# A change to a kernel

A Trainium2 kernel in raw Bass. Each change is traced through the code before it is run; then its result is given, and at the end why.

## The inputs

The reference program's inputs, by name, type and shape:

~~~text
L0_attn_x: float32 [4, 1024, 128]
L0_attn_w_q: float32 [128, 128]
L0_attn_w_k: float32 [128, 128]
L0_attn_w_v: float32 [128, 128]
L0_attn_w_o: float32 [128, 128]
L0_ffn_Wqkv: float32 [6, 128, 3072]
L0_ffn_q_scale: float32 [6, 64]
L0_ffn_k_scale: float32 [6, 64]
L0_ffn_Wo: float32 [6, 1024, 128]
L0_ffn_ln_g: float32 [6, 128]
L0_ffn_ln_b: float32 [6, 128]
L0_ffn_W1: float32 [6, 128, 682]
L0_ffn_b1: float32 [6, 682]
L0_ffn_W2: float32 [6, 341, 128]
L0_ffn_b2: float32 [6, 128]
~~~

## The kernel

This version passes the check below. Parts that the changes do not touch are left out, as marked.

~~~python
import numpy as np
import concourse.bass as bass
from concourse import mybir
from contextlib import ExitStack
F32 = mybir.dt.float32
BF16 = mybir.dt.bfloat16
ACT = mybir.ActivationFunctionType
ALU = mybir.AluOpType
AX = mybir.AxisListType
B, S, D = 4, 1024, 128
P = 128
T = S // P
CH = 512
C = S // CH
HA, DA = 16, 8
SCALE_A = 1.0 / float(np.sqrt(DA))
TERMS_Q = [0, 0, 1, 1, 0, 2]
TERMS_K = [0, 1, 0, 1, 2, 0]
SHIFT_ROW = 96
EPS = 1e-5
L, HB, DB, WIN = 6, 16, 64, 32
NP = HB // 2
SPAN = P + WIN
DI = 341
NJ = 3
DIP = NJ * P
HALF = DB
EXP_LN_SET = "natural_log_exp_and_others"
CONSTS = 4 * P + 3 * SPAN
ITEMS = 14
DVE_ITEMS = (0, 1, 2, 3, 4, 5, 6, 7, 10, 11, 12, 13)
ACT_ITEMS = (0, 2, 4, 6, 8, 9)
ND, NA = len(DVE_ITEMS), len(ACT_ITEMS)
def upto(items, n):
    return sum(i <= n for i in items)
def branch_a(nc, x, wA, cA, ident_d, causal_d, o_scr, xnt_scr, part_scr, m_scr):
    with ExitStack() as ctx:
        sb = lambda n, s, d=F32: ctx.enter_context(nc.sbuf_tensor(n, s, d))
        ps = lambda n: ctx.enter_context(nc.psum_tensor(n, [P, S], F32))
        sem = lambda n: ctx.enter_context(nc.semaphore(n))
# ... lines 41 to 46 left out
        sq = sb("a_sq", [P, T, D])
# ... lines 48 to 58 left out
        negm = sb("a_negm", [P, HA * T])
# ... lines 60 to 64 left out
        rec = sb("a_rec", [64, 2, CH])
# ... lines 66 to 81 left out
        scored, exped, masked, summed = sem("a_scored"), sem("a_exped"), sem("a_masked"), sem("a_summed")
        vh_ready, recd = sem("a_vh_ready"), sem("a_recd")
# ... lines 84 to 86 left out
        NDMA_STACK = 16 * 2 * len(TERMS_Q)
# ... lines 88 to 208 left out
        def _(act):
            with act.Fori(0, B) as b:
                act.wait_ge(ln, 1 + 7 * b + 6)
                nc.scalar.activation(std[:, :], var[:, :], ACT.Sqrt).then_inc(std_done, 1)
                nc.scalar.preload_act_table_set("exp_and_others")
                for part in range(3):
                    for side in range(2):
                        if part == 0:
                            act.wait_ge(parts_out, 1 + 32 * b)
                        act.wait_ge(rotated, 6 * b + 2 * part + side + 1)
                        nc.scalar.activation(parts[:, side, part, :], rest[:, side, :], ACT.Copy).then_inc(split, 1)
                act.wait_ge(v_proj, b + 1)
                nc.scalar.activation(v[:, :, :], banks[0][:, :].rearrange("p (t d) -> p t d", t=T), ACT.Copy).then_inc(v_ready, 1)
                with act.Fori(0, HA) as h:
                    g = b * HA + h
                    for kt in range(T):
                        act.wait_ge(scored, 8 * g + kt + 1)
                        if kt >= 4:
                            act.wait_ge(summed, 1 + 8 * g + kt - 3)
                        nc.scalar.activation(prob[:, kt % 4, :], banks[kt % 2][:, :], ACT.Exp, scale=SCALE_A).then_inc(exped, 1)
# ... lines 229 to 306 left out
def branch_b(nc, x, w_pair, w_oB, w_1, w_2, par_d, cB, cM, w_oA, xnt_scr, o_scr, out):
    with ExitStack() as ctx:
        sb = lambda n, s, d=F32: ctx.enter_context(nc.sbuf_tensor(n, s, d))
        ps = lambda n: ctx.enter_context(nc.psum_tensor(n, [P, S], F32))
        sem = lambda n: ctx.enter_context(nc.semaphore(n))
# ... lines 312 to 314 left out
        ident, pairsum, mean_w = (consts[:, i * P:(i + 1) * P] for i in range(3))
        cmask = consts[:, 3 * P:3 * P + 3 * SPAN].rearrange("p (m n) -> p m n", m=3)
        mask = sb("mask", [P, 3, 2, SPAN], BF16)
        identb = sb("identb", [P, P], BF16)
# ... lines 319 to 323 left out
        scales, par = sb("scales", [P, 4]), sb("par", [P, 9])
        xa, xb = sb("xa", [P, S + 1]), sb("xb", [P, S + 1])
        rcos, rsin, rsum = (sb(n, [P, 4, CH]) for n in ("rcos", "rsin", "rsum"))
        sq, ssq, lnss, rinv = (sb(n, [P, 4, CH]) for n in ("sq", "ssq", "lnss", "rinv"))
        qp = sb("qp", [P, 2, S + WIN])
        kk = sb("kk", [P, S])
        qpb = sb("qpb", [P, 2, S + WIN], BF16)
        kb = sb("kb", [P, WIN + S], BF16)
        negm = sb("negm", [P, T, 2])
        dm = sb("dm", [P, 2, S + WIN], BF16)
        va = sb("va", [P, T, 2, P])
        prob = sb("prob", [P, T, 2, SPAN])
        rec, ot = sb("rec", [P, CH]), sb("ot", [P, S])
        xcen, xsq, lnvar, rstd, xm, xnn = (t[:, 0:C, :].rearrange("p c n -> p (c n)")
                                           for t in (rcos, sq, lnss, rinv, rsin, rsum))
        gate, hid = sb("gate", [P, 2, CH]), sb("hid", [P, NJ, S])
        xtok, oa, yout = sb("xtok", [P, T, D]), sb("oa", [P, S]), sb("yout", [P, T, D])
        epsc = sb("epsc", [P, 2])
        pq, pS, po, py = (ps(n) for n in ("pq", "pS", "po", "py"))
        bank = lambda t, i: t[:, i * CH:(i + 1) * CH]
        const_in, base_in, woa_in = sem("const_in"), sem("base_in"), sem("woa_in")
        pool_init, dve_init = sem("pool_init"), sem("dve_init")
        wqk_in, wv_in, wo_in, ffw_in = sem("wqk_in"), sem("wv_in"), sem("wo_in"), sem("ffw_in")
        scales_in, xs_in, xtok_in, oa_in = sem("scales_in"), sem("xs_in"), sem("xtok_in"), sem("oa_in")
        table_ready = sem("table_ready")
        filled = sem("filled")
        dve_read, act_read = sem("dve_read"), sem("act_read")
        rot_sum = sem("rot_sum")
        ln_done, rinv_ready = sem("ln_done"), sem("rinv_ready")
        qk_ready = sem("qk_ready")
        bf_ready = sem("bf_ready")
        guard, negm_ready, diag_ready = sem("guard"), sem("negm_ready"), sem("diag_ready")
        scored, exped, valued = sem("scored"), sem("exped"), sem("valued")
        recd, o_ready, wo_done = sem("recd"), sem("o_ready"), sem("wo_done")
        xa_ready, xb_ready = sem("xa_ready"), sem("xb_ready")
        f_mean, f_cen, f_sq, f_var = sem("f_mean"), sem("f_cen"), sem("f_sq"), sem("f_var")
        f_ln, f_rstd, f_xm, f_xn = sem("f_ln"), sem("f_rstd"), sem("f_xm"), sem("f_xn")
        f_up, f_gate, f_hid, f_down = sem("f_up"), sem("f_gate"), sem("f_hid"), sem("f_down")
        straight, fin, fin_sum, out_saved = sem("straight"), sem("fin"), sem("fin_sum"), sem("out_saved")
        block = ctx.enter_context(nc.Block())
        proj_bank = lambda n: bank((pq, pS, po)[n % 6 // 2], n % 2)
        QK_BLOCKS = [(0, 0, 64), (1, 64, 128)]
        def units(eng, first, middle, last, before, after, batch_start, batch_end):
            with eng.Fori(0, B) as b:
                batch_start(b)
                with eng.Fori(0, L) as l:
                    f = b * L + l
                    before(b, l, f)
                    first(f, f * NP, l)
                    with eng.Fori(1, NP) as i:
                        middle(f, f * NP + i, l, i)
                    last(f, f * NP + NP, l)
                    after(b, l, f)
                batch_end(b)
        @block.sync
        def _(sp):
            for started in (out_saved,):
                sp.nop().then_inc(started, 1)
            sp.dma_start(consts[:, :], cM).then_inc(const_in, 16)
            sp.dma_start(base[:, :, :], cB).then_inc(base_in, 16)
            sp.dma_start(wo_a[:, :], w_oA).then_inc(woa_in, 16)
            with sp.Fori(0, B) as b:
                sp.wait_ge(fin, 1 + b)
                for lo, hi, off in ((0, 64, 0), (64, 128, 1)):
                    sp.dma_start(xa[lo:hi, off:off + S], xnt_scr[b, lo:hi, :]).then_inc(xs_in, 16)
                sp.dma_start(oa[:, :], o_scr[b]).then_inc(oa_in, 16)
                sp.wait_ge(fin_sum, 1 + b)
                sp.dma_start(xtok[:, :, :], x[b].rearrange("(t p) d -> p t d", p=P)).then_inc(xtok_in, 16)
                with sp.Fori(0, L) as l:
                    f = b * L + l
                    u = f * NP
                    sp.wait_ge(wo_done, 1 + u)
                    sp.dma_start(wqk[:, :], w_pair[l * NP, :, 0:4 * P]).then_inc(wqk_in, 16)
                    sp.dma_start(wv[:, :], w_pair[l * NP, :, 4 * P:5 * P]).then_inc(wv_in, 16)
                    sp.dma_start(wo[:, :], w_oB[l * NP]).then_inc(wo_in, 16)
                    sp.wait_ge(table_ready, 1 + 4 * f)
                    sp.dma_start(scales[:, :], par_d[l, :, 0:4]).then_inc(scales_in, 16)
                    sp.wait_ge(filled, 1 + ITEMS * u + 8)
                    sp.dma_start(wqk[:, :], w_pair[l * NP + 1, :, 0:4 * P]).then_inc(wqk_in, 16)
                    sp.wait_ge(xa_ready, 1 + f)
                    sp.dma_start(par[:, :], par_d[l, :, 4:13]).then_inc(ffw_in, 16)
                    sp.dma_start(w1[:, :], w_1[l]).then_inc(ffw_in, 16)
                    sp.dma_start(w2[:, :, :], w_2[l].rearrange("(j p) d -> p j d", p=P)).then_inc(ffw_in, 16)
                    with sp.Fori(1, NP - 1) as i:
                        sp.wait_ge(filled, 1 + ITEMS * (u + i - 1) + 10)
                        sp.dma_start(wv[:, :], w_pair[l * NP + i, :, 4 * P:5 * P]).then_inc(wv_in, 16)
                        sp.wait_ge(filled, 1 + ITEMS * (u + i) + 8)
                        sp.dma_start(wqk[:, :], w_pair[l * NP + i + 1, :, 0:4 * P]).then_inc(wqk_in, 16)
                        sp.wait_ge(wo_done, 1 + u + i)
                        sp.dma_start(wo[:, :], w_oB[l * NP + i]).then_inc(wo_in, 16)
                    sp.wait_ge(filled, 1 + ITEMS * (u + NP - 2) + 10)
                    sp.dma_start(wv[:, :], w_pair[l * NP + NP - 1, :, 4 * P:5 * P]).then_inc(wv_in, 16)
                    sp.wait_ge(wo_done, 1 + u + NP - 1)
                    sp.dma_start(wo[:, :], w_oB[l * NP + NP - 1]).then_inc(wo_in, 16)
                sp.wait_ge(fin_sum, 1 + b + 1)
                sp.dma_start(out[b].rearrange("(t p) d -> p t d", p=P), yout[:, :, :]).then_inc(out_saved, 16)
            sp.wait_ge(out_saved, 1 + 16 * B)
        @block.gpsimd
        def _(pool):
            for started in (qk_ready, rot_sum,):
                pool.nop().then_inc(started, 1)
            for t in (qp, qpb, dm):
                nc.gpsimd.memset(t[:, :, :], 0.0)
            nc.gpsimd.memset(kb[:, 0:WIN], 0.0)
            nc.gpsimd.memset(va[:, :, :, :], 1.0)
            nc.gpsimd.memset(onesb[:, :], 1.0)
            nc.gpsimd.memset(epsc[:, 0:1], EPS)
            nc.gpsimd.memset(epsc[:, 1:2], 12.0 * float(np.log(2.0)))
            nc.gpsimd.memset(zerob[:, :], 0.0).then_inc(pool_init, 1)
            pool.wait_ge(pool_init, 1)
            def add_rotated(u):
                for j in range(4):
                    pool.wait_ge(dve_read, 1 + ND * u + 2 * j + 2)
                    if j == 0:
                        pool.wait_ge(qk_ready, 1 + 6 * u)
                    nc.gpsimd.tensor_tensor(rsum[:, j, :], rcos[:, j, :], rsin[:, j, :], ALU.add).then_inc(rot_sum, 1)
            def diagonals(v):
                pool.wait_ge(negm_ready, T * v + T)
                pool.wait_ge(dve_init, 1)
                for h in range(2):
                    nc.gpsimd.tensor_tensor(dm[:, h, 0:S].rearrange("p (t n) -> p t n", t=T),
                                            identb[:, :].rearrange("p (o n) -> p o n", o=1).broadcast_to([P, T, P]),
                                            negm[:, :, h:h + 1].broadcast_to([P, T, P]), ALU.mult).then_inc(diag_ready, 1)
            def normalise(u, after_scores):
                for j in range(4):
                    pool.wait_ge(rinv_ready, 4 * u + j + 1)
                    if j == 0:
                        pool.wait_ge(rot_sum, 1 + 4 * u + 4)
                        if after_scores:
                            pool.wait_ge(scored, T * u)
                    c = j // 2
                    if j % 2 == 0:
                        for h, lo, hi in QK_BLOCKS:
                            pool.wait_ge(qk_ready, 1 + 6 * u + 3 * c + h)
                            nc.gpsimd.tensor_tensor(qp[lo:hi, h, c * CH:(c + 1) * CH], rsum[lo:hi, j, :],
                                                    rinv[lo:hi, j, :], ALU.mult).then_inc(qk_ready, 1)
                    else:
                        pool.wait_ge(qk_ready, 1 + 6 * u + 3 * c + 2)
                        nc.gpsimd.tensor_tensor(kk[:, c * CH:(c + 1) * CH], rsum[:, j, :], rinv[:, j, :],
                                                ALU.mult).then_inc(qk_ready, 1)
            def first(f, u, l):
                add_rotated(u)
                normalise(u, True)
            def middle(f, u, l, i):
                add_rotated(u)
                diagonals(u - 1)
                normalise(u, True)
            none = lambda b: None
            units(pool, first, middle, lambda f, u, l: diagonals(u - 1), lambda b, l, f: None, lambda b, l, f: None, none, none)
        @block.vector
        def _(dve):
            for started in (fin_sum, xa_ready, dve_read, o_ready,):
                dve.nop().then_inc(started, 1)
            dve.wait_ge(const_in, 16)
            nc.vector.memset(xa[64:128, 0:1], 0.0)
# ... lines 479 to 482 left out
            def rotate(u, start):
                if start is not None:
                    dve.wait_ge(table_ready, 1 + 4 * start + 4)
                dve.wait_ge(rot_sum, 1 + 4 * u)
                for n in range(8):
                    dve.wait_ge(filled, 1 + ITEMS * u + n + 1)
                    c, k = n // 4, n % 4
                    dst = (rcos, rsin)[k % 2][:, 2 * c + k // 2, :]
                    nc.vector.tensor_tensor(dst, proj_bank(n), table[:, k, c * CH:(c + 1) * CH],
                                            ALU.mult).then_inc(dve_read, 1)
            def maxima(v):
                for qt in range(T):
                    dve.wait_ge(guard, T * v + qt + 1)
                    nc.vector.tensor_reduce(negm[:, qt, :], bank(pS, qt % 2)[:, 0:2 * SPAN].rearrange("p (h n) -> p h n", h=2),
                                            axis=AX.X, op=ALU.max, negate=True).then_inc(negm_ready, 1)
            def divide(v):
                for half, src in ((0, pq), (1, po)):
                    dve.wait_ge(valued, 2 * v + half + 1)
                    dve.wait_ge(o_ready, 1 + 2 * v + half)
                    nc.vector.reciprocal(rec[0:64, :], src[64:128, 0:CH])
                    nc.vector.reciprocal(rec[64:128, :], src[0:64, CH:2 * CH]).then_inc(recd, 1)
                    dve.wait_ge(recd, 2 * v + half + 1)
                    cols = slice(half * CH, (half + 1) * CH)
                    nc.vector.tensor_tensor(ot[0:64, cols], src[0:64, 0:CH], rec[0:64, :], ALU.mult)
                    nc.vector.tensor_tensor(ot[64:128, cols], src[64:128, CH:2 * CH], rec[64:128, :],
                                            ALU.mult).then_inc(o_ready, 1)
            def clamp(u):
                for j in range(4):
                    dve.wait_ge(filled, 1 + ITEMS * u + 10 + j + 1)
                    nc.vector.tensor_scalar(ssq[:, j, :], bank(pq, j % 2), 1e-24, None, ALU.max).then_inc(dve_read, 1)
            def first(f, u, l):
                rotate(u, f)
                clamp(u)
            def middle(f, u, l, i):
                rotate(u, None)
                maxima(u - 1)
                divide(u - 1)
                clamp(u)
            def last(f, u, l):
                maxima(u - 1)
                divide(u - 1)
            def after(b, l, f):
                dve.wait_ge(wo_done, 1 + NP * f + NP)
                for c in range(C):
                    for lo, hi, off in ((0, 64, 0), (64, 128, 1)):
# ... lines 528 to 553 left out
            def batch_end(b):
# ... lines 555 to 561 left out
                nc.vector.tensor_tensor(yout[:, :, :], pq[:, :].rearrange("p (t d) -> p t d", t=T), xtok[:, :, :],
                                        ALU.add).then_inc(fin_sum, 1)
            units(dve, first, middle, last, lambda b, l, f: None, after, lambda b: None, batch_end)
        @block.scalar
        def _(act):
            for started in (table_ready,):
                act.nop().then_inc(started, 1)
            act.wait_ge(pool_init, 1)
            def squares(u, js):
                for j in js:
                    n = (0, 2, 4, 6)[j]
                    act.wait_ge(dve_read, 1 + ND * u + n + 1)
                    nc.scalar.activation(sq[:, j, :], proj_bank(n), ACT.Square).then_inc(act_read, 1)
            def round_qk(v):
                act.wait_ge(qk_ready, 1 + 6 * v + 6)
                nc.scalar.activation(kb[:, WIN:WIN + S], kk[:, :], ACT.Copy).then_inc(bf_ready, 1)
                nc.scalar.activation(qpb[:, :, 0:S], qp[:, :, 0:S], ACT.Copy).then_inc(bf_ready, 1)
            def exps(v):
                for kt in range(T):
                    act.wait_ge(scored, T * v + kt + 1)
                    nc.scalar.activation(prob[:, kt, :, :], bank(pS, kt % 2)[:, 0:2 * SPAN].rearrange("p (h n) -> p h n", h=2),
                                         ACT.Exp).then_inc(exped, 1)
            def values_norms(u):
                for n in range(2):
                    act.wait_ge(filled, 1 + ITEMS * u + 8 + n + 1)
                    src = bank(pq, n).rearrange("p (t h d) -> p t h d", t=4, h=2)
                    for h in range(2):
                        ins = nc.scalar.activation(va[:, 4 * n:4 * n + 4, h, h * 64:h * 64 + 64], src[:, :, h, :], ACT.Copy)
                    ins.then_inc(act_read, 1)
                for j in range(4):
                    act.wait_ge(dve_read, 1 + ND * u + 8 + j + 1)
                    nc.scalar.activation(lnss[:, j, :], ssq[:, j, :], ACT.Ln, scale=2.0 ** 24).then_inc(ln_done, 1)
                for j in range(4):
                    act.wait_ge(ln_done, 4 * u + j + 1)
                    if j == 0:
                        act.wait_ge(qk_ready, 1 + 6 * u)
                    nc.scalar.activation(rinv[:, j, :], lnss[:, j, :], ACT.Exp, scale=-0.5,
                                         bias=epsc[:, 1:2]).then_inc(rinv_ready, 1)
            def first(f, u, l):
                squares(u, range(4))
                values_norms(u)
            def middle(f, u, l, i):
                squares(u, (0, 1))
                round_qk(u - 1)
                squares(u, (2, 3))
                exps(u - 1)
                values_norms(u)
            def last(f, u, l):
                round_qk(u - 1)
                exps(u - 1)
            def after(b, l, f):
                for c in range(C):
                    act.wait_ge(f_cen, C * f + c + 1)
                    nc.scalar.activation(xsq[:, c * CH:(c + 1) * CH], xcen[:, c * CH:(c + 1) * CH], ACT.Square).then_inc(f_sq, 1)
                for c in range(C):
                    act.wait_ge(f_var, C * f + c + 1)
                    nc.scalar.activation(lnvar[:, c * CH:(c + 1) * CH], bank(pS, c), ACT.Ln, bias=epsc[:, 0:1]).then_inc(f_ln, 1)
                for c in range(C):
                    act.wait_ge(f_ln, C * f + c + 1)
                    nc.scalar.activation(rstd[:, c * CH:(c + 1) * CH], lnvar[:, c * CH:(c + 1) * CH], ACT.Exp,
                                         scale=-0.5).then_inc(f_rstd, 1)
                for c in range(C):
                    act.wait_ge(f_xm, C * f + c + 1)
                    if c == 0:
                        act.wait_ge(ffw_in, 48 * f + 48)
                    nc.scalar.activation(xnn[:, c * CH:(c + 1) * CH], xm[:, c * CH:(c + 1) * CH], ACT.Identity,
                                         scale=par[:, 0:1], bias=par[:, 1:2]).then_inc(f_xn, 1)
                for n in range(C * NJ):
                    j = n % NJ
                    act.wait_ge(f_up, C * NJ * f + n + 1)
                    nc.scalar.activation(gate[:, n % 2, :], (pq, pS)[n % 2][:, CH:2 * CH], ACT.Gelu,
                                         bias=par[:, 5 + j:6 + j]).then_inc(f_gate, 1)
            def before(b, l, f):
                nc.scalar.preload_act_table_set(EXP_LN_SET)
                act.wait_ge(base_in, 16)
                act.wait_ge(scales_in, 16 * f + 16)
                act.wait_ge(dve_read, 1 + ND * NP * f)
                for k in range(4):
                    nc.scalar.activation(table[:, k, :], base[:, k, :], ACT.Copy, scale=scales[:, k:k + 1]).then_inc(table_ready, 1)
            units(act, first, middle, last, before, after, lambda b: None, lambda b: None)
        @block.tensor
        def _(pe):
            for started in (fin, filled, wo_done,):
                pe.nop().then_inc(started, 1)
            pe.wait_ge(pool_init, 1)
            pe.wait_ge(dve_init, 1)
            pe.wait_ge(const_in, 16)
            pe.wait_ge(woa_in, 16)
            def project_qk(u):
                pe.wait_ge(wqk_in, 16 * u + 16)
                pe.wait_ge(dve_read, 1 + ND * u)
                for n in range(8):
                    if n >= 6:
                        pe.wait_ge(dve_read, 1 + ND * u + upto(DVE_ITEMS, n - 6))
                        pe.wait_ge(act_read, NA * u + upto(ACT_ITEMS, n - 6))
                    c, k = n // 4, n % 4
                    nc.tensor.matmul(proj_bank(n), wqk[:, k * P:(k + 1) * P], xa[:, c * CH:(c + 1) * CH],
                                     start=True, stop=True).then_inc(filled, 1)
            def project_v_and_norms(u, pq_free):
                pe.wait_ge(wv_in, 16 * u + 16)
                pq_free()
                for n in range(2):
                    for t in range(4):
                        tt = 4 * n + t
                        last = nc.tensor.matmul(bank(pq, n)[:, t * P:(t + 1) * P], xa[:, tt * P:(tt + 1) * P], wv[:, :],
                                                start=True, stop=True)
                    last.then_inc(filled, 1)
                for j in range(4):
                    n = 10 + j
                    pe.wait_ge(act_read, NA * u + upto(ACT_ITEMS, n - 2))
                    pe.wait_ge(dve_read, 1 + ND * u + upto(DVE_ITEMS, n - 2))
                    nc.tensor.matmul(bank(pq, j % 2), pairsum, sq[:, j, :], start=True, stop=True).then_inc(filled, 1)
            def attend(v, pq_free):
                pe.wait_ge(bf_ready, 2 * v + 2)
                pq_free()
                for qt in range(T):
                    if qt >= 2:
                        pe.wait_ge(negm_ready, T * v + qt - 1)
                    dst = bank(pS, qt % 2)
                    for h in range(2):
                        nc.tensor.matmul(dst[:, h * SPAN:(h + 1) * SPAN], qpb[:, h, qt * P:(qt + 1) * P],
                                         kb[:, qt * P:qt * P + SPAN], start=(h == 0), stop=False, skip_group_check=True)
                    nc.tensor.matmul(dst[:, 0:2 * SPAN], identb[:, :], mask[:, 2 if qt == 0 else 1, :, :],
                                     start=False, stop=True, skip_group_check=True).then_inc(guard, 1)
                def score(kt):
                    if kt < 2:
                        pe.wait_ge(negm_ready, T * v + T - 1 + kt)
                    else:
                        pe.wait_ge(exped, T * v + kt - 1)
                    dst = bank(pS, kt % 2)[:, 0:2 * SPAN]
                    nc.tensor.matmul(dst, kk[:, kt * P:(kt + 1) * P], qp[:, :, kt * P:kt * P + SPAN],
                                     start=True, stop=False)
                    nc.tensor.matmul(dst, identb[:, :], mask[:, 0, :, :], start=False, stop=False)
                    if kt == 0:
                        pe.wait_ge(diag_ready, 2 * v + 2)
                    nc.tensor.matmul(dst, onesb[:, :], dm[:, :, kt * P:kt * P + SPAN], start=False,
                                     stop=True).then_inc(scored, 1)
                def values(kt):
                    pe.wait_ge(exped, T * v + kt + 1)
                    if kt == 0:
                        pe.wait_ge(act_read, NA * v + NA)
                    if kt == 3:
                        pe.wait_ge(o_ready, 1 + 2 * v)
                    for half, dst in ((0, pq), (1, po)):
                        lo, hi = max(kt * P, half * CH), min(kt * P + SPAN, (half + 1) * CH)
# ... lines 707 to 719 left out
            def project_out(v):
                pe.wait_ge(o_ready, 1 + 2 * v + 2)
                pe.wait_ge(wo_in, 16 * v + 16)
                for c in range(C):
                    last = nc.tensor.matmul(bank(py, c), wo[:, :], ot[:, c * CH:(c + 1) * CH], start=False, stop=False,
                                            skip_group_check=True)
                last.then_inc(wo_done, 1)
            def batch_start(b):
                pass
# ... lines 729 to 736 left out
                                     stop=False, skip_group_check=True)
            def first(f, u, l):
                project_qk(u)
                project_v_and_norms(u, lambda: (pe.wait_ge(dve_read, 1 + ND * u + 8), pe.wait_ge(act_read, NA * u + 4)))
            def middle(f, u, l, i):
                v = u - 1
                project_qk(u)
                attend(v, lambda: (pe.wait_ge(dve_read, 1 + ND * u + 8), pe.wait_ge(act_read, NA * u + 4)))
                project_v_and_norms(u, lambda: pe.wait_ge(o_ready, 1 + 2 * v + 1))
                project_out(v)
            def last(f, u, l):
                attend(u - 1, lambda: pe.wait_ge(dve_read, 1 + ND * u))
                project_out(u - 1)
            def after(b, l, f):
                pe.wait_ge(xb_ready, f + 1)
                for c in range(C):
                    nc.tensor.matmul(bank(pq, c), mean_w, xb[:, c * CH:(c + 1) * CH], start=True, stop=True).then_inc(f_mean, 1)
                for c in range(C):
                    pe.wait_ge(f_sq, C * f + c + 1)
                    nc.tensor.matmul(bank(pS, c), mean_w, xsq[:, c * CH:(c + 1) * CH], start=True, stop=True).then_inc(f_var, 1)
                pe.wait_ge(f_xn, C * f + C)
                pe.wait_ge(ffw_in, 48 * f + 48)
                for n in range(C * NJ):
                    c, j = n // NJ, n % NJ
                    if n >= 2:
                        pe.wait_ge(f_hid, C * NJ * f + n - 1)
                    for k in range(2):
                        last = nc.tensor.matmul((pq, pS)[n % 2][:, k * CH:(k + 1) * CH],
                                                w1[:, k * DIP + j * P:k * DIP + (j + 1) * P],
                                                xnn[:, c * CH:(c + 1) * CH], start=True, stop=True)
                    last.then_inc(f_up, 1)
                for c in range(C):
                    pe.wait_ge(f_hid, C * NJ * f + (c + 1) * NJ)
                    for j in range(NJ):
                        last = nc.tensor.matmul(bank(py, c), w2[:, j, :], hid[:, j, c * CH:(c + 1) * CH],
                                                start=(j == 0), stop=(j == NJ - 1))
                    last.then_inc(f_down, 1)
# ... lines 774 to 784 left out
def build(nc, a, out):
    o_scr = nc.dram_tensor("o_scr", (B, D, S), F32).ap()
    xnt_scr = nc.dram_tensor("xnt_scr", (B, D, S), F32).ap()
    part_scr = nc.dram_tensor("part_scr", (2, 3, D, S), BF16).ap()
    m_scr = nc.dram_tensor("m_scr", (P, P), BF16).ap()
# ... lines 790 to 792 left out
def position_constants():
# ... lines 794 to 799 left out
    cA = np.stack([np.tile(np.cos(ang)[:, d // 2].T, (HA, 1)),
                   np.tile((np.sin(ang)[:, d // 2] * sign).T, (HA, 1))], 1).astype(f)
    half = np.arange(0, DB, 2, dtype=f)
# ... lines 803 to 811 left out
    cB = np.stack([np.tile(x.T, (2, 1)) for x in tabs], 1).astype(f)
# ... lines 813 to 816 left out
    first = np.where(n < WIN, off, by_query)
# ... lines 818 to 821 left out
def lay_out(i):
# ... lines 823 to 826 left out
    W = np.asarray(i["L0_ffn_Wqkv"]).reshape(L, D, 3, NP, 2, DB)
# ... lines 828 to 838 left out
    cols = lambda s: np.pad(s, ((0, 0), (0, DIP - DI))).reshape(L, NJ, P).transpose(0, 2, 1)
    par = c(np.concatenate([two(qs), two(qs[:, rot]), two(ks), two(ks[:, rot]),
                            np.asarray(i["L0_ffn_ln_g"])[:, :, None], np.asarray(i["L0_ffn_ln_b"])[:, :, None],
                            cols(b1[:, :DI]), cols(b1[:, DI:]), np.asarray(i["L0_ffn_b2"])[:, :, None]], 2))
    cA, cB, cM = position_constants()
    return {"x": c(np.asarray(i["L0_attn_x"])), "wA": wA, "w_oA": c(np.asarray(i["L0_attn_w_o"]).T), "w_pair": w_pair,
            "w_oB": w_oB, "w_1": w_1, "w_2": w_2, "par": par, "cA": cA, "cB": cB, "cM": cM}
def kernel(**inputs):
# ... lines 847 to 850 left out
    aps = {n: nc.dram_tensor(f"in_{n}", v.shape, mybir.dt.from_np(v.dtype), kind="ExternalInput").ap()
           for n, v in arrays.items()}
    out = nc.dram_tensor("out", (B, S, D), F32, kind="ExternalOutput").ap()
# ... lines 854 to 857 left out
~~~

## The check

Each version is built for the chip and then run in the instruction-level simulator with its race detector on. The run must end, and the outputs must be finite and agree with the reference within bounds. A version can fail by a data race, a semaphore race, a deadlock, NaN or inf, wrong values, a read of memory that it has not written, or a refusal by the build. The simulator fills memory that was never written with NaN and refuses most reads of bytes that still belong to an earlier tile. The race detector takes semaphore waits and drains, with what follows from them, as order. Queue order serves between TensorE's matmuls and transposes, except in the row-tile case below; on another engine it does not order a compute instruction's write after an earlier compute instruction's read, whatever the distance. It also counts as data races, when nothing orders them, two engines on one PSUM bank and 32-partition quadrant, reads included; two matmuls from different row tiles of one tiling mode into one bank and quadrant; and two Pool instructions in which different Q7 cores both read or both write the same 16 partitions, the cores being counted from each operand's start partition. A wait on an engine's compute instruction covers its earlier compute instructions. Most reads of SBUF or PSUM bytes last written under another tensor's name are refused, padding included.

## Change 1, to the kernel above

~~~diff
--- before.py
+++ after.py
@@ -28,8 +28,8 @@
 EXP_LN_SET = "natural_log_exp_and_others"
 CONSTS = 4 * P + 3 * SPAN
 ITEMS = 14
-DVE_ITEMS = (0, 1, 2, 3, 4, 5, 6, 7, 10, 11, 12, 13)
-ACT_ITEMS = (0, 2, 4, 6, 8, 9)
+DVE_ITEMS = (0, 1, 2, 3, 4, 5, 6, 7, 8, 9, 10, 11)
+ACT_ITEMS = (0, 2, 4, 6, 12, 13)
 ND, NA = len(DVE_ITEMS), len(ACT_ITEMS)
 def upto(items, n):
     return sum(i <= n for i in items)
@@ -333,7 +333,7 @@
         dm = sb("dm", [P, 2, S + WIN], BF16)
         va = sb("va", [P, T, 2, P])
         prob = sb("prob", [P, T, 2, SPAN])
-        rec, ot = sb("rec", [P, CH]), sb("ot", [P, S])
+        rec, lnden, ot = sb("rec", [P, 2, CH]), sb("lnden", [P, 2, CH]), sb("ot", [P, S])
         xcen, xsq, lnvar, rstd, xm, xnn = (t[:, 0:C, :].rearrange("p c n -> p (c n)")
                                            for t in (rcos, sq, lnss, rinv, rsin, rsum))
         gate, hid = sb("gate", [P, 2, CH]), sb("hid", [P, NJ, S])
@@ -353,15 +353,16 @@
         qk_ready = sem("qk_ready")
         bf_ready = sem("bf_ready")
         guard, negm_ready, diag_ready = sem("guard"), sem("negm_ready"), sem("diag_ready")
+        rec_ready, lnden_done = sem("rec_ready"), sem("lnden_done")
         scored, exped, valued = sem("scored"), sem("exped"), sem("valued")
-        recd, o_ready, wo_done = sem("recd"), sem("o_ready"), sem("wo_done")
+        o_ready, wo_done = sem("o_ready"), sem("wo_done")
         xa_ready, xb_ready = sem("xa_ready"), sem("xb_ready")
         f_mean, f_cen, f_sq, f_var = sem("f_mean"), sem("f_cen"), sem("f_sq"), sem("f_var")
         f_ln, f_rstd, f_xm, f_xn = sem("f_ln"), sem("f_rstd"), sem("f_xm"), sem("f_xn")
         f_up, f_gate, f_hid, f_down = sem("f_up"), sem("f_gate"), sem("f_hid"), sem("f_down")
         straight, fin, fin_sum, out_saved = sem("straight"), sem("fin"), sem("fin_sum"), sem("out_saved")
         block = ctx.enter_context(nc.Block())
-        proj_bank = lambda n: bank((pq, pS, po)[n % 6 // 2], n % 2)
+        proj_bank = lambda n: bank((po, pS, pq)[n % 6 // 2], n % 2)
         QK_BLOCKS = [(0, 0, 64), (1, 64, 128)]
         def units(eng, first, middle, last, before, after, batch_start, batch_end):
             with eng.Fori(0, B) as b:
@@ -382,6 +383,7 @@
             sp.dma_start(consts[:, :], cM).then_inc(const_in, 16)
             sp.dma_start(base[:, :, :], cB).then_inc(base_in, 16)
             sp.dma_start(wo_a[:, :], w_oA).then_inc(woa_in, 16)
+            sp.dma_start(scales[:, :], par_d[0, :, 0:4]).then_inc(scales_in, 16)
             with sp.Fori(0, B) as b:
                 sp.wait_ge(fin, 1 + b)
                 for lo, hi, off in ((0, 64, 0), (64, 128, 1)):
@@ -396,8 +398,8 @@
                     sp.dma_start(wqk[:, :], w_pair[l * NP, :, 0:4 * P]).then_inc(wqk_in, 16)
                     sp.dma_start(wv[:, :], w_pair[l * NP, :, 4 * P:5 * P]).then_inc(wv_in, 16)
                     sp.dma_start(wo[:, :], w_oB[l * NP]).then_inc(wo_in, 16)
-                    sp.wait_ge(table_ready, 1 + 4 * f)
-                    sp.dma_start(scales[:, :], par_d[l, :, 0:4]).then_inc(scales_in, 16)
+                    sp.wait_ge(table_ready, 1 + 4 * f + 4)
+                    sp.dma_start(scales[:, :], par_d[l + 1, :, 0:4]).then_inc(scales_in, 16)
                     sp.wait_ge(filled, 1 + ITEMS * u + 8)
                     sp.dma_start(wqk[:, :], w_pair[l * NP + 1, :, 0:4 * P]).then_inc(wqk_in, 16)
                     sp.wait_ge(xa_ready, 1 + f)
@@ -405,13 +407,13 @@
                     sp.dma_start(w1[:, :], w_1[l]).then_inc(ffw_in, 16)
                     sp.dma_start(w2[:, :, :], w_2[l].rearrange("(j p) d -> p j d", p=P)).then_inc(ffw_in, 16)
                     with sp.Fori(1, NP - 1) as i:
-                        sp.wait_ge(filled, 1 + ITEMS * (u + i - 1) + 10)
+                        sp.wait_ge(filled, 1 + ITEMS * (u + i))
                         sp.dma_start(wv[:, :], w_pair[l * NP + i, :, 4 * P:5 * P]).then_inc(wv_in, 16)
                         sp.wait_ge(filled, 1 + ITEMS * (u + i) + 8)
                         sp.dma_start(wqk[:, :], w_pair[l * NP + i + 1, :, 0:4 * P]).then_inc(wqk_in, 16)
                         sp.wait_ge(wo_done, 1 + u + i)
                         sp.dma_start(wo[:, :], w_oB[l * NP + i]).then_inc(wo_in, 16)
-                    sp.wait_ge(filled, 1 + ITEMS * (u + NP - 2) + 10)
+                    sp.wait_ge(filled, 1 + ITEMS * (u + NP - 1))
                     sp.dma_start(wv[:, :], w_pair[l * NP + NP - 1, :, 4 * P:5 * P]).then_inc(wv_in, 16)
                     sp.wait_ge(wo_done, 1 + u + NP - 1)
                     sp.dma_start(wo[:, :], w_oB[l * NP + NP - 1]).then_inc(wo_in, 16)
@@ -420,7 +422,7 @@
             sp.wait_ge(out_saved, 1 + 16 * B)
         @block.gpsimd
         def _(pool):
-            for started in (qk_ready, rot_sum,):
+            for started in (rot_sum,):
                 pool.nop().then_inc(started, 1)
             for t in (qp, qpb, dm):
                 nc.gpsimd.memset(t[:, :, :], 0.0)
@@ -438,41 +440,24 @@
                         pool.wait_ge(qk_ready, 1 + 6 * u)
                     nc.gpsimd.tensor_tensor(rsum[:, j, :], rcos[:, j, :], rsin[:, j, :], ALU.add).then_inc(rot_sum, 1)
             def diagonals(v):
-                pool.wait_ge(negm_ready, T * v + T)
-                pool.wait_ge(dve_init, 1)
-                for h in range(2):
-                    nc.gpsimd.tensor_tensor(dm[:, h, 0:S].rearrange("p (t n) -> p t n", t=T),
-                                            identb[:, :].rearrange("p (o n) -> p o n", o=1).broadcast_to([P, T, P]),
-                                            negm[:, :, h:h + 1].broadcast_to([P, T, P]), ALU.mult).then_inc(diag_ready, 1)
-            def normalise(u, after_scores):
-                for j in range(4):
-                    pool.wait_ge(rinv_ready, 4 * u + j + 1)
-                    if j == 0:
-                        pool.wait_ge(rot_sum, 1 + 4 * u + 4)
-                        if after_scores:
-                            pool.wait_ge(scored, T * u)
-                    c = j // 2
-                    if j % 2 == 0:
-                        for h, lo, hi in QK_BLOCKS:
-                            pool.wait_ge(qk_ready, 1 + 6 * u + 3 * c + h)
-                            nc.gpsimd.tensor_tensor(qp[lo:hi, h, c * CH:(c + 1) * CH], rsum[lo:hi, j, :],
-                                                    rinv[lo:hi, j, :], ALU.mult).then_inc(qk_ready, 1)
-                    else:
-                        pool.wait_ge(qk_ready, 1 + 6 * u + 3 * c + 2)
-                        nc.gpsimd.tensor_tensor(kk[:, c * CH:(c + 1) * CH], rsum[:, j, :], rinv[:, j, :],
-                                                ALU.mult).then_inc(qk_ready, 1)
-            def first(f, u, l):
-                add_rotated(u)
-                normalise(u, True)
+                for part in range(2):
+                    tiles = slice(part * T // 2, (part + 1) * T // 2)
+                    pool.wait_ge(negm_ready, T * v + (part + 1) * T // 2)
+                    if part == 0:
+                        pool.wait_ge(dve_init, 1)
+                    for h in range(2):
+                        nc.gpsimd.tensor_tensor(dm[:, h, part * CH:(part + 1) * CH].rearrange("p (t n) -> p t n", n=P),
+                                                identb[:, :].rearrange("p (o n) -> p o n", o=1).broadcast_to([P, T // 2, P]),
+                                                negm[:, tiles, h:h + 1].broadcast_to([P, T // 2, P]),
+                                                ALU.mult).then_inc(diag_ready, 1)
             def middle(f, u, l, i):
                 add_rotated(u)
                 diagonals(u - 1)
-                normalise(u, True)
             none = lambda b: None
-            units(pool, first, middle, lambda f, u, l: diagonals(u - 1), lambda b, l, f: None, lambda b, l, f: None, none, none)
+            units(pool, lambda f, u, l: add_rotated(u), middle, lambda f, u, l: diagonals(u - 1), lambda b, l, f: None, lambda b, l, f: None, none, none)
         @block.vector
         def _(dve):
-            for started in (fin_sum, xa_ready, dve_read, o_ready,):
+            for started in (fin_sum, xa_ready, dve_read, o_ready, qk_ready,):
                 dve.nop().then_inc(started, 1)
             dve.wait_ge(const_in, 16)
             nc.vector.memset(xa[64:128, 0:1], 0.0)
@@ -495,32 +480,46 @@
                     dve.wait_ge(guard, T * v + qt + 1)
                     nc.vector.tensor_reduce(negm[:, qt, :], bank(pS, qt % 2)[:, 0:2 * SPAN].rearrange("p (h n) -> p h n", h=2),
                                             axis=AX.X, op=ALU.max, negate=True).then_inc(negm_ready, 1)
-            def divide(v):
-                for half, src in ((0, pq), (1, po)):
-                    dve.wait_ge(valued, 2 * v + half + 1)
-                    dve.wait_ge(o_ready, 1 + 2 * v + half)
-                    nc.vector.reciprocal(rec[0:64, :], src[64:128, 0:CH])
-                    nc.vector.reciprocal(rec[64:128, :], src[0:64, CH:2 * CH]).then_inc(recd, 1)
-                    dve.wait_ge(recd, 2 * v + half + 1)
-                    cols = slice(half * CH, (half + 1) * CH)
-                    nc.vector.tensor_tensor(ot[0:64, cols], src[0:64, 0:CH], rec[0:64, :], ALU.mult)
-                    nc.vector.tensor_tensor(ot[64:128, cols], src[64:128, CH:2 * CH], rec[64:128, :],
-                                            ALU.mult).then_inc(o_ready, 1)
+            def divide(v, half):
+                src = (pq, po)[half]
+                cols = slice(half * CH, (half + 1) * CH)
+                dve.wait_ge(rec_ready, 2 * v + half + 1)
+                nc.vector.tensor_tensor(ot[0:64, cols], src[0:64, 0:CH], rec[0:64, half, :], ALU.mult)
+                nc.vector.tensor_tensor(ot[64:128, cols], src[64:128, CH:2 * CH], rec[64:128, half, :],
+                                        ALU.mult).then_inc(o_ready, 1)
+            def normalise(u):
+                for n, j in enumerate((1, 3, 0, 2)):
+                    c = j // 2
+                    if n == 0:
+                        dve.wait_ge(rinv_ready, 4 * u + 4)
+                        dve.wait_ge(rot_sum, 1 + 4 * u + 4)
+                        dve.wait_ge(scored, 1 + T * u)
+                    if j % 2 == 0:
+                        for h, lo, hi in QK_BLOCKS:
+                            nc.vector.tensor_tensor(qp[lo:hi, h, c * CH:(c + 1) * CH], rsum[lo:hi, j, :],
+                                                    rinv[lo:hi, j, :], ALU.mult).then_inc(qk_ready, 1)
+                    else:
+                        nc.vector.tensor_tensor(kk[:, c * CH:(c + 1) * CH], rsum[:, j, :], rinv[:, j, :],
+                                                ALU.mult).then_inc(qk_ready, 1)
             def clamp(u):
                 for j in range(4):
-                    dve.wait_ge(filled, 1 + ITEMS * u + 10 + j + 1)
+                    dve.wait_ge(filled, 1 + ITEMS * u + 8 + j + 1)
                     nc.vector.tensor_scalar(ssq[:, j, :], bank(pq, j % 2), 1e-24, None, ALU.max).then_inc(dve_read, 1)
             def first(f, u, l):
                 rotate(u, f)
                 clamp(u)
+                normalise(u)
             def middle(f, u, l, i):
                 rotate(u, None)
                 maxima(u - 1)
-                divide(u - 1)
                 clamp(u)
+                divide(u - 1, 0)
+                divide(u - 1, 1)
+                normalise(u)
             def last(f, u, l):
                 maxima(u - 1)
-                divide(u - 1)
+                divide(u - 1, 0)
+                divide(u - 1, 1)
             def after(b, l, f):
                 dve.wait_ge(wo_done, 1 + NP * f + NP)
                 for c in range(C):
@@ -564,7 +563,7 @@
             units(dve, first, middle, last, lambda b, l, f: None, after, lambda b: None, batch_end)
         @block.scalar
         def _(act):
-            for started in (table_ready,):
+            for started in (table_ready, act_read,):
                 act.nop().then_inc(started, 1)
             act.wait_ge(pool_init, 1)
             def squares(u, js):
@@ -572,43 +571,60 @@
                     n = (0, 2, 4, 6)[j]
                     act.wait_ge(dve_read, 1 + ND * u + n + 1)
                     nc.scalar.activation(sq[:, j, :], proj_bank(n), ACT.Square).then_inc(act_read, 1)
-            def round_qk(v):
-                act.wait_ge(qk_ready, 1 + 6 * v + 6)
+            def round_qk(u):
+                act.wait_ge(qk_ready, 1 + 6 * u + 2)
                 nc.scalar.activation(kb[:, WIN:WIN + S], kk[:, :], ACT.Copy).then_inc(bf_ready, 1)
-                nc.scalar.activation(qpb[:, :, 0:S], qp[:, :, 0:S], ACT.Copy).then_inc(bf_ready, 1)
-            def exps(v):
-                for kt in range(T):
-                    act.wait_ge(scored, T * v + kt + 1)
+                act.wait_ge(qk_ready, 1 + 6 * u + 6)
+                for h, lo, hi in QK_BLOCKS:
+                    ins = nc.scalar.activation(qpb[lo:hi, h, 0:S], qp[lo:hi, h, 0:S], ACT.Copy)
+                ins.then_inc(bf_ready, 1)
+            def exps(v, kts):
+                for kt in kts:
+                    act.wait_ge(scored, 1 + T * v + kt + 1)
                     nc.scalar.activation(prob[:, kt, :, :], bank(pS, kt % 2)[:, 0:2 * SPAN].rearrange("p (h n) -> p h n", h=2),
                                          ACT.Exp).then_inc(exped, 1)
-            def values_norms(u):
-                for n in range(2):
-                    act.wait_ge(filled, 1 + ITEMS * u + 8 + n + 1)
-                    src = bank(pq, n).rearrange("p (t h d) -> p t h d", t=4, h=2)
-                    for h in range(2):
-                        ins = nc.scalar.activation(va[:, 4 * n:4 * n + 4, h, h * 64:h * 64 + 64], src[:, :, h, :], ACT.Copy)
-                    ins.then_inc(act_read, 1)
+            def invert(v, half):
+                src = (pq, po)[half]
+                act.wait_ge(valued, 2 * v + half + 1)
+                nc.scalar.activation(lnden[0:64, half, :], src[64:128, 0:CH], ACT.Ln)
+                nc.scalar.activation(lnden[64:128, half, :], src[0:64, CH:2 * CH], ACT.Ln).then_inc(lnden_done, 1)
+                act.wait_ge(lnden_done, 2 * v + half + 1)
+                nc.scalar.activation(rec[:, half, :], lnden[:, half, :], ACT.Exp, scale=-1.0).then_inc(rec_ready, 1)
+            def norms(u):
                 for j in range(4):
                     act.wait_ge(dve_read, 1 + ND * u + 8 + j + 1)
                     nc.scalar.activation(lnss[:, j, :], ssq[:, j, :], ACT.Ln, scale=2.0 ** 24).then_inc(ln_done, 1)
                 for j in range(4):
                     act.wait_ge(ln_done, 4 * u + j + 1)
-                    if j == 0:
-                        act.wait_ge(qk_ready, 1 + 6 * u)
                     nc.scalar.activation(rinv[:, j, :], lnss[:, j, :], ACT.Exp, scale=-0.5,
                                          bias=epsc[:, 1:2]).then_inc(rinv_ready, 1)
+            def take_v(u):
+                for n in range(2):
+                    act.wait_ge(filled, 1 + ITEMS * u + 12 + n + 1)
+                    src = bank(pq, n).rearrange("p (t h d) -> p t h d", t=4, h=2)
+                    for h in range(2):
+                        ins = nc.scalar.activation(va[:, 4 * n:4 * n + 4, h, h * 64:h * 64 + 64], src[:, :, h, :], ACT.Copy)
+                    ins.then_inc(act_read, 1)
             def first(f, u, l):
                 squares(u, range(4))
-                values_norms(u)
+                norms(u)
+                take_v(u)
+                round_qk(u)
             def middle(f, u, l, i):
-                squares(u, (0, 1))
-                round_qk(u - 1)
-                squares(u, (2, 3))
-                exps(u - 1)
-                values_norms(u)
+                squares(u, range(4))
+                norms(u)
+                exps(u - 1, range(6))
+                invert(u - 1, 0)
+                exps(u - 1, range(6, T))
+                invert(u - 1, 1)
+                take_v(u)
+                round_qk(u)
             def last(f, u, l):
-                round_qk(u - 1)
-                exps(u - 1)
+                next_table(f + 1)
+                exps(u - 1, range(6))
+                invert(u - 1, 0)
+                exps(u - 1, range(6, T))
+                invert(u - 1, 1)
             def after(b, l, f):
                 for c in range(C):
                     act.wait_ge(f_cen, C * f + c + 1)
@@ -633,15 +649,17 @@
                                          bias=par[:, 5 + j:6 + j]).then_inc(f_gate, 1)
             def before(b, l, f):
                 nc.scalar.preload_act_table_set(EXP_LN_SET)
+            def next_table(f):
                 act.wait_ge(base_in, 16)
                 act.wait_ge(scales_in, 16 * f + 16)
                 act.wait_ge(dve_read, 1 + ND * NP * f)
                 for k in range(4):
                     nc.scalar.activation(table[:, k, :], base[:, k, :], ACT.Copy, scale=scales[:, k:k + 1]).then_inc(table_ready, 1)
+            next_table(0)
             units(act, first, middle, last, before, after, lambda b: None, lambda b: None)
         @block.tensor
         def _(pe):
-            for started in (fin, filled, wo_done,):
+            for started in (fin, filled, wo_done, scored,):
                 pe.nop().then_inc(started, 1)
             pe.wait_ge(pool_init, 1)
             pe.wait_ge(dve_init, 1)
@@ -653,27 +671,34 @@
                 for n in range(8):
                     if n >= 6:
                         pe.wait_ge(dve_read, 1 + ND * u + upto(DVE_ITEMS, n - 6))
-                        pe.wait_ge(act_read, NA * u + upto(ACT_ITEMS, n - 6))
+                        pe.wait_ge(act_read, 1 + NA * u + upto(ACT_ITEMS, n - 6))
+                    elif n == 4:
+                        pe.wait_ge(act_read, 1 + NA * u)
                     c, k = n // 4, n % 4
                     nc.tensor.matmul(proj_bank(n), wqk[:, k * P:(k + 1) * P], xa[:, c * CH:(c + 1) * CH],
                                      start=True, stop=True).then_inc(filled, 1)
-            def project_v_and_norms(u, pq_free):
+            def norms(u):
+                pe.wait_ge(dve_read, 1 + ND * u + 8)
+                pe.wait_ge(act_read, 1 + NA * u + 4)
+                for j in range(4):
+                    if j >= 2:
+                        pe.wait_ge(dve_read, 1 + ND * u + 8 + j - 1)
+                    nc.tensor.matmul(bank(pq, j % 2), pairsum, sq[:, j, :], start=True, stop=True).then_inc(filled, 1)
+            def project_v(u, v):
                 pe.wait_ge(wv_in, 16 * u + 16)
-                pq_free()
+                if v is None:
+                    pe.wait_ge(dve_read, 1 + ND * u + ND)
+                else:
+                    pe.wait_ge(o_ready, 1 + 2 * v + 1)
                 for n in range(2):
                     for t in range(4):
                         tt = 4 * n + t
                         last = nc.tensor.matmul(bank(pq, n)[:, t * P:(t + 1) * P], xa[:, tt * P:(tt + 1) * P], wv[:, :],
                                                 start=True, stop=True)
                     last.then_inc(filled, 1)
-                for j in range(4):
-                    n = 10 + j
-                    pe.wait_ge(act_read, NA * u + upto(ACT_ITEMS, n - 2))
-                    pe.wait_ge(dve_read, 1 + ND * u + upto(DVE_ITEMS, n - 2))
-                    nc.tensor.matmul(bank(pq, j % 2), pairsum, sq[:, j, :], start=True, stop=True).then_inc(filled, 1)
-            def attend(v, pq_free):
+            def maxima(v, read):
                 pe.wait_ge(bf_ready, 2 * v + 2)
-                pq_free()
+                read()
                 for qt in range(T):
                     if qt >= 2:
                         pe.wait_ge(negm_ready, T * v + qt - 1)
@@ -683,6 +708,7 @@
                                          kb[:, qt * P:qt * P + SPAN], start=(h == 0), stop=False, skip_group_check=True)
                     nc.tensor.matmul(dst[:, 0:2 * SPAN], identb[:, :], mask[:, 2 if qt == 0 else 1, :, :],
                                      start=False, stop=True, skip_group_check=True).then_inc(guard, 1)
+            def attend(v, pq_free):
                 def score(kt):
                     if kt < 2:
                         pe.wait_ge(negm_ready, T * v + T - 1 + kt)
@@ -692,14 +718,15 @@
                     nc.tensor.matmul(dst, kk[:, kt * P:(kt + 1) * P], qp[:, :, kt * P:kt * P + SPAN],
                                      start=True, stop=False)
                     nc.tensor.matmul(dst, identb[:, :], mask[:, 0, :, :], start=False, stop=False)
-                    if kt == 0:
-                        pe.wait_ge(diag_ready, 2 * v + 2)
+                    if kt in (0, 3):
+                        pe.wait_ge(diag_ready, 4 * v + (2 if kt == 0 else 4))
                     nc.tensor.matmul(dst, onesb[:, :], dm[:, :, kt * P:kt * P + SPAN], start=False,
                                      stop=True).then_inc(scored, 1)
                 def values(kt):
                     pe.wait_ge(exped, T * v + kt + 1)
                     if kt == 0:
-                        pe.wait_ge(act_read, NA * v + NA)
+                        pe.wait_ge(act_read, 1 + NA * v + NA)
+                        pq_free()
                     if kt == 3:
                         pe.wait_ge(o_ready, 1 + 2 * v)
                     for half, dst in ((0, pq), (1, po)):
@@ -737,16 +764,21 @@
                                      stop=False, skip_group_check=True)
             def first(f, u, l):
                 project_qk(u)
-                project_v_and_norms(u, lambda: (pe.wait_ge(dve_read, 1 + ND * u + 8), pe.wait_ge(act_read, NA * u + 4)))
+                norms(u)
+                project_v(u, None)
             def middle(f, u, l, i):
                 v = u - 1
                 project_qk(u)
-                attend(v, lambda: (pe.wait_ge(dve_read, 1 + ND * u + 8), pe.wait_ge(act_read, NA * u + 4)))
-                project_v_and_norms(u, lambda: pe.wait_ge(o_ready, 1 + 2 * v + 1))
+                maxima(v, lambda: (pe.wait_ge(dve_read, 1 + ND * u + 8), pe.wait_ge(act_read, 1 + NA * u + 4)))
+                norms(u)
+                attend(v, lambda: pe.wait_ge(dve_read, 1 + ND * u + ND))
+                project_v(u, v)
                 project_out(v)
             def last(f, u, l):
-                attend(u - 1, lambda: pe.wait_ge(dve_read, 1 + ND * u))
-                project_out(u - 1)
+                v = u - 1
+                maxima(v, lambda: pe.wait_ge(act_read, 1 + NA * v + NA))
+                attend(v, lambda: None)
+                project_out(v)
             def after(b, l, f):
                 pe.wait_ge(xb_ready, f + 1)
                 for c in range(C):
@@ -840,6 +872,7 @@
     par = c(np.concatenate([two(qs), two(qs[:, rot]), two(ks), two(ks[:, rot]),
                             np.asarray(i["L0_ffn_ln_g"])[:, :, None], np.asarray(i["L0_ffn_ln_b"])[:, :, None],
                             cols(b1[:, :DI]), cols(b1[:, DI:]), np.asarray(i["L0_ffn_b2"])[:, :, None]], 2))
+    par = c(np.concatenate([par, par[:1]], 0))
     cA, cB, cM = position_constants()
     return {"x": c(np.asarray(i["L0_attn_x"])), "wA": wA, "w_oA": c(np.asarray(i["L0_attn_w_o"]).T), "w_pair": w_pair,
             "w_oB": w_oB, "w_1": w_1, "w_2": w_2, "par": par, "cA": cA, "cB": cB, "cM": cM}
~~~

### Trace

1. Inventory, in diff order.
 - DVE_ITEMS and ACT_ITEMS: norms become items 8-11, value projections 12-13.
 - rec becomes [P,2,CH]; lnden [P,2,CH] is new.
 - Semaphores: rec_ready and lnden_done in, recd out.
 - proj_bank order becomes po, pS, pq.
 - SP: scales are loaded once before the loops, then for l+1; the wv waits move.
 - Pool: qk_ready's seed and normalise leave; diagonals works in halves.
 - DVE: divide per half, normalise in order j = 1,3,0,2, clamp at items 8-11.
 - ACT: act_read seeded; round_qk, exps, invert, norms, take_v, next_table.
 - PE: scored seeded; norms, project_v, maxima and attend separated; diag_ready waits at kt 0 and 3.
 - lay_out appends par[:1].
 Partly left out, among others: after, attend, batch_end, values, build, lay_out; they are not guessed at.

2. Do the item counts agree? ND = 12 and NA = 6 as before. Per unit, DVE increments dve_read 8 times in rotate and 4 in clamp; ACT increments act_read 4 times in squares and 2 in take_v. PE increments filled 8 + 4 + 2 = 14, in the order qk, norms, v. clamp waits 8+j+1 and take_v 12+n+1, which match.

3. Scales and table. The first load gives scales_in 16; next_table(0) needs 16, base_in and dve_read 1, all available, and brings table_ready to 5. In layer f SP waits `1 + 4 * f + 4`, so table f has finished reading scales before row l+1 overwrites them. next_table(f+1) needs 16(f+1)+16: at f = 23 that is 400, and 1 + 24 loads give 400. Row l+1 reaches 6, which exists through `np.concatenate([par, par[:1]], 0)` and holds layer 0 for the next batch. Does the early table write overtake rotate's reads? `dve_read, 1 + ND * NP * f` with f+1 covers all eight units of the layer. next_table(0) runs Copy before the preload; the Trainium skill's ScalarE page lists copy among the filler of every table set.

4. Weights. For wv of unit u+i, SP waits filled 1+14(u+i); project_v(u+i-1) supplies the fourteenth item before project_out(u+i-1). So wv is free, and SP never waits on work that needs the same wv. wqk still waits for eight items, wo for wo_done.

5. PSUM in project_qk(u).
 - n = 0,1 write po. Earlier readers are divide(u-2,1) and invert, closed by project_out's `o_ready, 1 + 2 * v + 2`. After a first unit, po's items 6,7 are closed by dve_read 1+12u and the act_read wait in PE norms.
 - n = 2,3 write pS; values waited exped for every kt called.
 - n = 4,5 write pq: `elif n == 4: pe.wait_ge(act_read, 1 + NA * u)` covers take_v(u-1).
 - n = 6 needs one DVE and one ACT read, n = 7 two and one: exactly the readers of items 0 and 1.
 Where a batch changes, the ordering of pq against DVE's final read rests on unprinted lines.

6. norms(u) writes pq after dve_read +8 and act_read +4, so items 4,5 are read and sq is complete. j = 2 waits dve_read +9, the clamp of bank 0; j = 3 waits +10. values(0) then runs pq_free, dve_read 1+12u+12, before overwriting pq. In last, the act_read wait covers take_v(v). project_v(u,v) waits o_ready 1+2v+1, which follows divide half 0 and, through rec_ready, invert half 0. A first unit waits for all clamps instead.

7. Could PE and an engine meet on a bank during invert? Half 0 spans output columns 0:512. Tiles kt = 0..3 reach it; kt = 4 starts at 512 and touches only po. ACT reads pq after valued 2v+1 and DVE only after rec_ready, so those reads do not overlap either. The line incrementing valued is unprinted; its consumer count, two per unit, is unchanged.

8. Is there a cycle in a middle trip? PE: qk(u), maxima(v), norms(u), attend(v), v(u), out(v). DVE: rotate(u), maxima(v), clamp(u), divide, normalise(u). ACT: squares(u), norms(u), six exps, invert 0, two exps, invert 1, take_v, round_qk. PE maxima needs only DVE maxima; clamp needs PE norms, which follow; ACT norms precede exps, matching attend. invert 0 after six exps: values(3) needs exped 4, and score(7) needs exped 6, available. Pool add_rotated(u) needs qk_ready from normalise(u-1). No cycle appears.

9. Seeded counts. scored starts at 1: exps wait 1+8v+kt+1, normalise 1+8u; at u = 0 it passes on the seed. qk_ready moves wholly to DVE: kk gives increments 1,2, qp gives 3-6. round_qk waits +2 for kk and +6 for qp. Each counter has one incrementing engine, so no two engines' increments meet one wait.

10. Write-after-read on moved work.
 - kk and qp in normalise(u): PE's reads are closed by scored; ACT's round_qk(u-1) reads by rinv_ready(u), a later ACT instruction.
 - rinv and lnss on ACT: DVE finished normalise(u-1) before round_qk(u-1) passed, which also carries rinv_ready back to ACT, so the removed qk_ready wait is covered.
 - rsum: Pool waits qk_ready 1+6u.
 - rcos/rsin: rotate waits rot_sum 1+4u; the FFN's reuse follows normalise's rot_sum +4.
 - ssq: clamp(u) follows normalise(u-1)'s rinv_ready.
 - sq: take_v(u-1) waited later PE items than norms.
 - kb and qpb: round_qk(u) follows exps(u-1), whose scored comes after PE maxima.
 - va: take_v(u) follows project_v, issued after attend.
 - ot: rec_ready comes from valued(v), after project_out(v-1).

11. The halved diagonals: increments per unit become 4. kt = 0,1,2 read dm up to column 416, inside part 0; kt = 3 reads 384:544 and waits 4v+4. Part 0 needs negm 0:4 and waits 8v+4. Overwriting dm while attend(v-1) reads it is excluded because negm_ready(v) comes from guard(v), after those matmuls. maxima(v) overwriting negm follows normalise(v)'s scored wait, which implies Pool's reads through diag_ready. In branch_b all Pool operands start at partition 0.

12. New operands. Both Ln instructions together fill lnden[:, half] before `lnden_done` releases Exp, so no unwritten bytes are read. Reuse of lnden and rec for v+1 is ordered by rec_ready, DVE, o_ready, PE, valued, ACT. ACT reads 64 PSUM partitions and writes SBUF at the other half; the removed reciprocals had the same shift on DVE, and the Trainium skill does not say ACT forbids it. The denominators are sums of exponentials against va's ones, hence positive, and Exp(-Ln) is finite; measured Exp error of some 165 ULP is small. qpb's unwritten halves keep Pool's zeros, as do qp's. Growth is 6 KiB; printed tensors leave ample room.

13. Forecast. No fault follows from the printed lines. The riskiest new access is project_v's write to pq while ACT and DVE are finishing half 0; `pe.wait_ge(o_ready, 1 + 2 * v + 1)` closes it, through rec_ready. The remaining doubt lies in the unprinted batch boundary and in the Ln/Exp accuracy. The version should pass.

Verdict before the run: it passes the check (chance of passing: 82 in 100).

### Result

The version passed the check.

## Why change 1 passed

A near version failed with a data race:

~~~text
PsumBankConflict: PSUM bank conflict (core 0): Activation READ(pq) and the earlier PE WRITE(pq) both use PSUM bank 0, partitions 0-31, and nothing orders them: the earlier instruction is PE instruction #4349 and engine Activation is only synchronized with PE instructions through #4344.
Prior Instruction I-2210 :  PE Matmult wait:S[dve_read]>=R[PE_tmp_2207] out=[dt.float32@pq_set:[[1024, 128], [1, 512]]] in=[dt.float32@xa_set:[[1025, 128], [1, 512]], dt.float32@wqk_set:[[512, 128], [1, 128]]] start_tensor_calc=True stop_tensor_calc=True tile_size=(128, 128) tile_position=(0, 0)  update:S[filled]++1
[cut]
~~~

From that version to this one (the hunks that bear on the fault; 4 others are left out):

~~~diff
--- before.py
+++ after.py
@@ -363,5 +363,5 @@
         straight, fin, fin_sum, out_saved = sem("straight"), sem("fin"), sem("fin_sum"), sem("out_saved")
         block = ctx.enter_context(nc.Block())
-        proj_bank = lambda n: bank((pq, pS, po)[n % 6 // 2], n % 2)
+        proj_bank = lambda n: bank((po, pS, pq)[n % 6 // 2], n % 2)
         QK_BLOCKS = [(0, 0, 64), (1, 64, 128)]
         def units(eng, first, middle, last, before, after, batch_start, batch_end):
@@ -564,5 +564,5 @@
         @block.scalar
         def _(act):
-            for started in (table_ready,):
+            for started in (table_ready, act_read,):
                 act.nop().then_inc(started, 1)
             act.wait_ge(pool_init, 1)
@@ -672,5 +672,7 @@
                     if n >= 6:
                         pe.wait_ge(dve_read, 1 + ND * u + upto(DVE_ITEMS, n - 6))
-                        pe.wait_ge(act_read, NA * u + upto(ACT_ITEMS, n - 6))
+                        pe.wait_ge(act_read, 1 + NA * u + upto(ACT_ITEMS, n - 6))
+                    elif n == 4:
+                        pe.wait_ge(act_read, 1 + NA * u)
                     c, k = n // 4, n % 4
                     nc.tensor.matmul(proj_bank(n), wqk[:, k * P:(k + 1) * P], xa[:, c * CH:(c + 1) * CH],
~~~

The place most easily broken is `pq` between `take_v(u-1)` and `project_qk(u)`. Value projections are now the unit's last items, and ACT copies them from `pq`. The wait `dve_read, 1 + ND * u` is met by the clamps, which run before `project_v`, so it says nothing about those copies.

The near version still had `pq` first in `proj_bank`, with no `act_read` wait before n = 6. Its message shows that write: a PE matmul from `wqk` and `xa` into `pq`'s first 512 columns, waiting on `dve_read`, unordered against an ACT read of `pq` bank 0. The reader is likely `take_v`, since `squares` waits on `dve_read` for its own item; the message does not name the line.

Here `(po, pS, pq)` moves `pq` to n = 4, 5, and `pe.wait_ge(act_read, 1 + NA * u)` first demands the seed plus six reads per earlier unit, both `take_v` reads included. The original also began with `pq`, but projected V earlier and, before reusing each bank of `pq` for norms, waited on `act_read` for the V copy out of that bank; the clamps followed those norms.

The deciding rule, two engines on one bank and quadrant unordered, is the message's; the PSUM page gives the hazard behind it, since such accesses at the same time raise a hardware error.

The trace in hindsight. The forecast was right. Step 5 decided it: it quoted the n = 4 wait and said it "covers take_v(u-1)", which is the near version's gap. Step 13 named a different access, `project_v`'s write behind `o_ready`, as the riskiest; that one is closed too. One clause is false, without effect on the verdict: step 8 says that PE maxima "needs only DVE maxima", but PE `maxima` also waits on `bf_ready` from `round_qk(v)` and, through `read()`, on `dve_read` and `act_read` for the rotations and squares of u. All of that work comes earlier on its engines, so the step's conclusion that there is no cycle stands. Steps 5, 7 and 8 lean on partly printed lines: the batch change, where `valued` is incremented, and how `attend` calls `score` and `values`. The pass settles these for the simulator, and the accuracy doubt over Ln and Exp for the check's bounds. The shifted ACT read from PSUM in step 12 ran in the simulator; on a chip it is not run.

To carry over. When a producer into a shared PSUM tensor moves to the end of an iteration, check that the next iteration's first write there waits on that producer's own reader; an older wait on another engine may now be met before the moved work.
